# Rewrite of the layernorm + S4 + NF4 GLU kernel to three-product float32r matmuls, with activations, down weights and residuals spilled to DRAM and the SBUF/PSUM pools reshaped

A Trainium2 kernel in Tile, reviewed for correctness before it was run.

## The reference

~~~python
import numpy as np
import jax
import jax.numpy as jnp
def _softmax(x, axis=-1):
    return jax.nn.softmax(x, axis=axis)
def _gelu(x):
    return jax.nn.gelu(x, approximate=True)
def _silu(x):
    return jax.nn.silu(x)
def _sigmoid(x):
    return jax.nn.sigmoid(x)
def _layernorm(x, axis=-1, eps=1e-05):
    m = jnp.mean(x, axis=axis, keepdims=True)
    v = jnp.var(x, axis=axis, keepdims=True)
    return (x - m) / jnp.sqrt(v + eps)
def _scatter_add(tgt, idx, src, axis=0):
    return tgt.at[idx].add(src)
def _segment_sum(src, seg, n):
    return jax.ops.segment_sum(src, seg, n)
kernel_name = 'mk_prb_d1_jaxref_r8_c7faed'
def setup_inputs(seed: int=0):
    np.random.seed(seed)
    _w = jnp.asarray
    def _L0_attn_setup():
        import jax, jax.numpy as jnp
        import numpy as np
        N_STATE = 64
        SEQ_L = 512
        BATCH, HCH = (16, 64)
        DT_MIN, DT_MAX = (0.001, 0.1)
        def _make_DPLR_HiPPO(N):
            P = np.sqrt(1 + 2 * np.arange(N))
            A = P[:, None] * P[None, :]
            A = np.tril(A) - np.diag(np.arange(N))
            nhippo = -A
            p = 0.5 * np.sqrt(2 * np.arange(1, N + 1) + 1.0)
            q = 2 * p
            S = nhippo + p[:, None] * q[None, :]
            Lambda, V = np.linalg.eig(S)
            Vc = V.conj().T
            p_t = Vc @ p
            q_t = Vc @ q.conj()
            return (Lambda, p_t, q_t, Vc)
        def _ri(z):
            return np.stack([z.real, z.imag], axis=-1).astype(np.float32)
        def _cplx(x_ri):
            return x_ri[..., 0] + 1j * x_ri[..., 1]
        def _s4_kernel(Lambda, p, q, B, Ct, step, L):
            Omega = jnp.exp(-2j * jnp.pi * (jnp.arange(L) / L))
            g = 2.0 / step * ((1.0 - Omega) / (1.0 + Omega))
            c = 2.0 / (1.0 + Omega)
            denom = g[:, None] - Lambda[None, :]
            cauchy = lambda v: (v[None, :] / denom).sum(-1)
            k00 = cauchy(Ct.conj() * B)
            k01 = cauchy(Ct.conj() * p)
            k10 = cauchy(q.conj() * B)
            k11 = cauchy(q.conj() * p)
            at_roots = c * (k00 - k01 * (1.0 / (1.0 + k11)) * k10)
            return jnp.fft.ifft(at_roots, L).real
        key = jax.random.key(seed)
        k_u, k_ct, k_b, k_d, k_ls = jax.random.split(key, 5)
        Lambda, p, q, Vc = _make_DPLR_HiPPO(N_STATE)
        u = jax.random.normal(k_u, (BATCH, HCH, SEQ_L), dtype=jnp.float32)
        Ct_ri = jax.random.normal(k_ct, (1, N_STATE, 2), dtype=jnp.float32) / np.sqrt(N_STATE)
        Bp = jax.random.normal(k_b, (N_STATE, 1), dtype=jnp.float32) / np.sqrt(N_STATE)
        D = jax.random.uniform(k_d, (1,), dtype=jnp.float32)
        log_step = jax.random.uniform(k_ls, (1,), dtype=jnp.float32, minval=np.log(DT_MIN), maxval=np.log(DT_MAX))
        return {'u': u, 'Lambda_ri': jnp.asarray(_ri(Lambda)), 'p_ri': jnp.asarray(_ri(p)), 'q_ri': jnp.asarray(_ri(q)), 'Vc_ri': jnp.asarray(_ri(Vc)), 'Ct_ri': Ct_ri, 'Bp': Bp, 'D': D, 'log_step': log_step}
    _L0_attn_in = _L0_attn_setup()
    def _L0_ffn_setup():
        import jax, jax.numpy as jnp
        import numpy as np
        BLOCK = 64
        NF4_CODE = jnp.array([-1.0, -0.6961928009986877, -0.5250730514526367, -0.39491748809814453, -0.28444138169288635, -0.18477343022823334, -0.09105003625154495, 0.0, 0.07958029955625534, 0.16093020141124725, 0.24611230194568634, 0.33791524171829224, 0.44070982933044434, 0.5626170039176941, 0.7229568362236023, 1.0], dtype=jnp.float32)
        def dequant_nf4(q, absmax, shape):
            w = NF4_CODE[q.reshape(-1)]
            w = w.reshape(-1, BLOCK) * absmax[:, None]
            return w.reshape(shape)
        key = jax.random.key(seed)
        ks = jax.random.split(key, 7)
        HD, M = (512, 1792)
        nblk = HD * M // BLOCK
        x = jax.random.normal(ks[0], (2, 256, HD), dtype=jnp.float32)
        gate_q = jax.random.randint(ks[1], (M, HD), 0, 16, dtype=jnp.int32)
        up_q = jax.random.randint(ks[2], (M, HD), 0, 16, dtype=jnp.int32)
        down_q = jax.random.randint(ks[3], (HD, M), 0, 16, dtype=jnp.int32)
        gate_absmax = jax.random.uniform(ks[4], (nblk,), dtype=jnp.float32) * 0.05
        up_absmax = jax.random.uniform(ks[5], (nblk,), dtype=jnp.float32) * 0.05
        down_absmax = jax.random.uniform(ks[6], (nblk,), dtype=jnp.float32) * 0.05
        return {'x': x, 'gate_q': gate_q, 'gate_absmax': gate_absmax, 'up_q': up_q, 'up_absmax': up_absmax, 'down_q': down_q, 'down_absmax': down_absmax}
    _L0_ffn_in = _L0_ffn_setup()
    _d = {'L0_attn_u': _L0_attn_in['u'], 'L0_attn_Lambda_ri': _L0_attn_in['Lambda_ri'], 'L0_attn_p_ri': _L0_attn_in['p_ri'], 'L0_attn_q_ri': _L0_attn_in['q_ri'], 'L0_attn_Vc_ri': _L0_attn_in['Vc_ri'], 'L0_attn_Ct_ri': _L0_attn_in['Ct_ri'], 'L0_attn_Bp': _L0_attn_in['Bp'], 'L0_attn_D': _L0_attn_in['D'], 'L0_attn_log_step': _L0_attn_in['log_step'], 'L0_ffn_gate_q': _L0_ffn_in['gate_q'], 'L0_ffn_gate_absmax': _L0_ffn_in['gate_absmax'], 'L0_ffn_up_q': _L0_ffn_in['up_q'], 'L0_ffn_up_absmax': _L0_ffn_in['up_absmax'], 'L0_ffn_down_q': _L0_ffn_in['down_q'], 'L0_ffn_down_absmax': _L0_ffn_in['down_absmax']}
    _x0 = _d['L0_attn_u']
    _d['L0_attn_u'] = jax.random.normal(jax.random.fold_in(jax.random.key(seed), 1), (4, 512, 512), dtype=_x0.dtype)
    del _x0
    return _d
def reference(L0_attn_u, L0_attn_Lambda_ri, L0_attn_p_ri, L0_attn_q_ri, L0_attn_Vc_ri, L0_attn_Ct_ri, L0_attn_Bp, L0_attn_D, L0_attn_log_step, L0_ffn_gate_q, L0_ffn_gate_absmax, L0_ffn_up_q, L0_ffn_up_absmax, L0_ffn_down_q, L0_ffn_down_absmax):
    def _L0_attn_ref(u, Lambda_ri, p_ri, q_ri, Vc_ri, Ct_ri, Bp, D, log_step):
        import jax, jax.numpy as jnp
        import numpy as np
        N_STATE = 64
        SEQ_L = 512
        BATCH, HCH = (16, 64)
        DT_MIN, DT_MAX = (0.001, 0.1)
        def _make_DPLR_HiPPO(N):
            P = np.sqrt(1 + 2 * np.arange(N))
            A = P[:, None] * P[None, :]
            A = np.tril(A) - np.diag(np.arange(N))
            nhippo = -A
            p = 0.5 * np.sqrt(2 * np.arange(1, N + 1) + 1.0)
            q = 2 * p
            S = nhippo + p[:, None] * q[None, :]
            Lambda, V = np.linalg.eig(S)
            Vc = V.conj().T
            p_t = Vc @ p
            q_t = Vc @ q.conj()
            return (Lambda, p_t, q_t, Vc)
        def _ri(z):
            return np.stack([z.real, z.imag], axis=-1).astype(np.float32)
        def _cplx(x_ri):
            return x_ri[..., 0] + 1j * x_ri[..., 1]
        def _s4_kernel(Lambda, p, q, B, Ct, step, L):
            Omega = jnp.exp(-2j * jnp.pi * (jnp.arange(L) / L))
            g = 2.0 / step * ((1.0 - Omega) / (1.0 + Omega))
            c = 2.0 / (1.0 + Omega)
            denom = g[:, None] - Lambda[None, :]
            cauchy = lambda v: (v[None, :] / denom).sum(-1)
            k00 = cauchy(Ct.conj() * B)
            k01 = cauchy(Ct.conj() * p)
            k10 = cauchy(q.conj() * B)
            k11 = cauchy(q.conj() * p)
            at_roots = c * (k00 - k01 * (1.0 / (1.0 + k11)) * k10)
            return jnp.fft.ifft(at_roots, L).real
        L = u.shape[-1]
        Lambda = _cplx(Lambda_ri)
        p = _cplx(p_ri)
        q = _cplx(q_ri)
        Vc = _cplx(Vc_ri)
        Ct = _cplx(Ct_ri).reshape(-1)
        B = (Vc @ Bp.astype(Vc.dtype)).reshape(-1)
        step = jnp.exp(log_step)[0]
        K = _s4_kernel(Lambda, p, q, B, Ct, step, L).astype(u.dtype)
        n = 2 * L
        y = jnp.fft.irfft(jnp.fft.rfft(u, n=n) * jnp.fft.rfft(K, n=n), n=n)[..., :L]
        return y + D[0] * u
    def _L0_ffn_ref(x, gate_q, gate_absmax, up_q, up_absmax, down_q, down_absmax):
        import jax, jax.numpy as jnp
        import numpy as np
        BLOCK = 64
        NF4_CODE = jnp.array([-1.0, -0.6961928009986877, -0.5250730514526367, -0.39491748809814453, -0.28444138169288635, -0.18477343022823334, -0.09105003625154495, 0.0, 0.07958029955625534, 0.16093020141124725, 0.24611230194568634, 0.33791524171829224, 0.44070982933044434, 0.5626170039176941, 0.7229568362236023, 1.0], dtype=jnp.float32)
        def dequant_nf4(q, absmax, shape):
            w = NF4_CODE[q.reshape(-1)]
            w = w.reshape(-1, BLOCK) * absmax[:, None]
            return w.reshape(shape)
        HD = x.shape[-1]
        M = gate_q.shape[0]
        Wg = dequant_nf4(gate_q, gate_absmax, (M, HD))
        Wu = dequant_nf4(up_q, up_absmax, (M, HD))
        Wd = dequant_nf4(down_q, down_absmax, (HD, M))
        g = jnp.einsum('bsh,mh->bsm', x, Wg)
        u = jnp.einsum('bsh,mh->bsm', x, Wu)
        h = jax.nn.silu(g) * u
        return jnp.einsum('bsm,hm->bsh', h, Wd)
    x = L0_attn_u
    xn = _layernorm(x, axis=-1)
    x = x + _L0_attn_ref(xn, L0_attn_Lambda_ri, L0_attn_p_ri, L0_attn_q_ri, L0_attn_Vc_ri, L0_attn_Ct_ri, L0_attn_Bp, L0_attn_D, L0_attn_log_step) + _L0_ffn_ref(xn, L0_ffn_gate_q, L0_ffn_gate_absmax, L0_ffn_up_q, L0_ffn_up_absmax, L0_ffn_down_q, L0_ffn_down_absmax)
    return x
_drawn_inputs = setup_inputs
def setup_inputs(seed=0):
    import zlib
    import numpy as np
    out = dict(_drawn_inputs(seed))
    spreads = {}
    factors = {'L0_attn_Lambda_ri': 8.0,
     'L0_attn_p_ri': 8.0,
     'L0_attn_q_ri': 8.0,
     'L0_attn_Vc_ri': 8.0,
     'L0_attn_Ct_ri': 8.0,
     'L0_attn_Bp': 8.0,
     'L0_ffn_gate_absmax': 3.802,
     'L0_ffn_up_absmax': 3.832,
     'L0_ffn_down_absmax': 3.833}
    for name, (base, spread) in spreads.items():
        noise = np.random.default_rng([zlib.crc32(name.encode()), seed]).standard_normal(out[name].shape)
        drawn = base * np.exp(spread * noise) if base else spread * noise
        out[name] = jnp.asarray(drawn.astype(out[name].dtype))
    for name, factor in factors.items():
        out[name] = (out[name] * factor).astype(out[name].dtype)
    return out
~~~

## The kernel before

This version passed the check below.

~~~python
from contextlib import ExitStack
import concourse.bass as bass
import concourse.tile as tile
from concourse import mybir
from concourse.masks import make_identity
from concourse._compat import with_exitstack
F32 = mybir.dt.float32
I32 = mybir.dt.int32
AF = mybir.ActivationFunctionType
ALU = mybir.AluOpType
AX = mybir.AxisListType
PSUM = bass.MemoryType.PSUM
P = 128
NTOK = 2048
HD = 512
M = 1792
NS = 64
L = 512
NTB = NTOK // 512
NTT = NTOK // P
NMT = M // P
NC = HD // P
GROUPS = ((0, 1, 2, 3, 4), (5, 6, 7, 8, 9), (10, 11, 12, 13))
EPS = 1e-5
NF4_CODE = (
    -1.0, -0.6961928009986877, -0.5250730514526367, -0.39491748809814453,
    -0.28444138169288635, -0.18477343022823334, -0.09105003625154495, 0.0,
    0.07958029955625534, 0.16093020141124725, 0.24611230194568634, 0.33791524171829224,
    0.44070982933044434, 0.5626170039176941, 0.7229568362236023, 1.0,
)
CHORDS = (
    (0.30380722880363464, 1.1266505718231201), (0.1301555633544922, 0.12570476531982422),
    (0.09966795146465302, 0.014562472701072693), (0.09105003625154495, 0.0),
    (0.08134990185499191, -0.0017696022987365723), (0.0918029397726059, -0.029296517372131348),
    (0.12190717458724976, -0.16882604360580444), (0.2770431637763977, -1.2163453102111816),
)
LOG2E = 1.4426950408889634
LN2_HI = 0.693359375
LN2_LO = -2.12194440054690583e-4
ROUND = 12582912.0
EXP_C = (1 / 5040, 1 / 720, 1 / 120, 1 / 24, 1 / 6, 0.5, 1.0, 1.0)
@with_exitstack
def layernorm_s4_nf4_glu_kernel(
    ctx: ExitStack,
    tc: tile.TileContext,
    x: bass.AP,
    gate_q: bass.AP,
    up_q: bass.AP,
    down_q: bass.AP,
    gate_s: bass.AP,
    up_s: bass.AP,
    down_s: bass.AP,
    s4_cols: bass.AP,
    s4_row: bass.AP,
    trig: bass.AP,
    cos_col: bass.AP,
    dft: bass.AP,
    twist: bass.AP,
    out: bass.AP,
):
    nc = tc.nc
    V, S, G, T = nc.vector, nc.scalar, nc.gpsimd, nc.tensor
    const = ctx.enter_context(tc.tile_pool(name="const", bufs=1))
    work = ctx.enter_context(tc.tile_pool(name="work", bufs=2))
    ps_t = ctx.enter_context(tc.tile_pool(name="ps_t", bufs=2, space=PSUM))
    ps_gu = ctx.enter_context(tc.tile_pool(name="ps_gu", bufs=2, space=PSUM))
    ps_o = ctx.enter_context(tc.tile_pool(name="ps_o", bufs=2, space=PSUM))
    ident = const.tile([P, P], F32, tag="ident", name="ident")
    make_identity(nc, ident)
    xs = [const.tile([P, HD], F32, tag=f"x{t}", name=f"x{t}") for t in range(NTT)]
    xnT = [const.tile([P, NC, 512], F32, tag=f"xnT{b}", name=f"xnT{b}") for b in range(NTB)]
    def load_x(tb):
        for t in range(4 * tb, 4 * tb + 4):
            nc.sync.dma_start(xs[t], x[bass.ts(t, P), :])
    def norm(tb):
        stats = work.tile([P, 4, 6], F32, tag="stats", name=f"stats{tb}")
        mv = work.tile([P, 4, 2], F32, tag="mv", name=f"mv{tb}")
        for j in range(4):
            V.bn_stats(stats[:, j, :], xs[4 * tb + j])
            V.bn_aggr(mv[:, j, :], stats[:, j, :])
        ve = work.tile([P, 4], F32, tag="ve", name=f"ve{tb}")
        sd = work.tile([P, 4], F32, tag="sd", name=f"sd{tb}")
        r0 = work.tile([P, 4], F32, tag="r0", name=f"r0{tb}")
        nt = work.tile([P, 4], F32, tag="nt", name=f"nt{tb}")
        rstd = work.tile([P, 4], F32, tag="rstd", name=f"rstd{tb}")
        V.tensor_scalar(ve, mv[:, :, 1], EPS, None, ALU.add)
        S.activation(sd, ve, AF.Sqrt)
        V.reciprocal(r0, sd)
        V.tensor_tensor(nt, r0, r0, ALU.mult)
        V.tensor_tensor(nt, nt, ve, ALU.mult)
        V.tensor_scalar(nt, nt, -0.5, 1.5, ALU.mult, ALU.add)
        V.tensor_tensor(rstd, r0, nt, ALU.mult)
        for j in range(4):
            t = 4 * tb + j
            xn = work.tile([P, HD], F32, tag="xn", name=f"xn{t}")
            V.tensor_scalar(
                xn, xs[t], mv[:, j, 0:1], rstd[:, j : j + 1], ALU.subtract, ALU.mult
            )
            pt = ps_t.tile([P, NC, P], F32, tag="pt", name=f"pt{t}")
            for c in range(NC):
                T.transpose(pt[:, c, :], xn[:, bass.ts(c, P)], ident)
            S.copy(xnT[tb][:, :, bass.ts(j, P)], pt)
    def dequant(kind, m):
        src_q, src_s, bufs = {
            "g": (gate_q, gate_s, 2), "u": (up_q, up_s, 2), "d": (down_q, down_s, 6),
        }[kind]
        n = f"{kind}{m}"
        q = work.tile([P, 512], I32, tag="q", name=f"q_{n}", bufs=3)
        sc = work.tile([P, 512], F32, tag="sc", name=f"sc_{n}", bufs=3)
        nc.sync.dma_start(q, src_q[m])
        for h in range(2):
            nc.sync.dma_start(
                sc[bass.ts(h, 64), :],
                src_s[2 * m + h : 2 * m + h + 1, :].to_broadcast([64, 512]),
            )
        q7 = work.tile([P, 512], F32, tag="q7", name=f"q7_{n}", bufs=3)
        S.activation(q7, q, AF.Copy, bias=-7.0)
        v = work.tile([P, 8, 512], F32, tag="big", name=f"v_{n}")
        for j, i in enumerate((4, 3, 5, 2, 6, 1, 7, 0)):
            slope, off = CHORDS[i]
            sign = 1.0 if i > 3 else -1.0
            S.activation(
                v[:, j, :], q7, AF.Relu if j < 2 else AF.Copy,
                scale=sign * slope, bias=sign * off,
            )
        V.tensor_tensor(v[:, 0:4, :], v[:, 0:4, :], v[:, 4:8, :], ALU.max)
        V.tensor_tensor(v[:, 0:2, :], v[:, 0:2, :], v[:, 2:4, :], ALU.max)
        V.tensor_tensor(v[:, 0, :], v[:, 0, :], v[:, 1, :], ALU.subtract)
        w = work.tile([P, 512], F32, tag=f"w{kind}", name=f"w_{n}", bufs=bufs)
        G.tensor_tensor(w, v[:, 0, :], sc, ALU.mult)
        return w
    toep = const.tile([P, L], F32, tag="toep", name="toep")
    row = const.tile([P, 66], F32, tag="row", name="row")
    roots = {}
    def s4_roots():
        small = lambda k, name, dt=F32: const.tile([P, k], dt, tag=name, name=name)
        cols = small(136, "cols")
        ccol = small(4, "ccol")
        a = work.tile([P, 8, 512], F32, tag="big", name="s4a")
        nc.sync.dma_start(cols, s4_cols)
        nc.sync.dma_start(row, s4_row.to_broadcast([P, 66]))
        nc.sync.dma_start(ccol, cos_col)
        for j in range(2):
            nc.sync.dma_start(a[:, j, :], trig[j : j + 1, :].to_broadcast([P, 512]))
        ls = row[:, 65:66]
        k, r, y, step, tinv = (small(1, n) for n in ("e_k", "e_r", "e_y", "step", "tinv"))
        e2 = small(1, "e_2", I32)
        V.tensor_scalar(k, ls, LOG2E, ROUND, ALU.mult, ALU.add)
        V.tensor_scalar(k, k, ROUND, None, ALU.subtract)
        V.scalar_tensor_tensor(r, k, -LN2_HI, ls, ALU.mult, ALU.add)
        V.scalar_tensor_tensor(r, k, -LN2_LO, r, ALU.mult, ALU.add)
        V.tensor_scalar(y, r, EXP_C[0], EXP_C[1], ALU.mult, ALU.add)
        for coef in EXP_C[2:]:
            V.tensor_scalar(y, y, r, coef, ALU.mult, ALU.add)
        V.tensor_scalar(e2, k, 127.0, 8388608.0, ALU.add, ALU.mult)
        V.tensor_tensor(step, y, e2.bitcast(F32), ALU.mult)
        V.reciprocal(tinv, step)
        V.tensor_scalar(tinv, tinv, 2.0, None, ALU.mult)
        vb = const.tile([P, 2, NS], F32, tag="vb", name="vb")
        V.tensor_tensor(
            vb,
            cols[:, 8:136].rearrange("p (k r) -> p r k", r=2),
            row[:, 0:NS].unsqueeze(1).to_broadcast([P, 2, NS]),
            ALU.mult,
        )
        bp = const.tile([P, 2, 2], F32, tag="bp", name="bp")
        V.tensor_reduce(bp[:, 0, :], vb, AX.X, ALU.add)
        V.tensor_copy(bp[:, 1, :], cols[:, 2:4])
        u = const.tile([P, 2, 2, 2], F32, tag="u", name="u")
        for j in range(2):
            p1 = const.tile([P, 2, 2], F32, tag=f"p1{j}", name=f"p1{j}")
            p2 = const.tile([P, 2, 2], F32, tag=f"p2{j}", name=f"p2{j}")
            V.tensor_scalar(p1, bp, cols[:, 4 + 2 * j : 5 + 2 * j], None, ALU.mult)
            V.tensor_scalar(p2, bp, cols[:, 5 + 2 * j : 6 + 2 * j], None, ALU.mult)
            V.tensor_tensor(u[:, j, :, 0], p1[:, :, 0], p2[:, :, 1], ALU.add)
            V.tensor_tensor(u[:, j, :, 1], p1[:, :, 1], p2[:, :, 0], ALU.subtract)
        vv = const.tile([P, 4, 2], F32, tag="vv", name="vv")
        uf = u.rearrange("p a b r -> p (a b) r")
        V.tensor_copy(vv[0:NS], uf[0:NS])
        V.tensor_scalar(vv[NS:P, :, 0], uf[NS:P, :, 1], -1.0, None, ALU.mult)
        V.tensor_copy(vv[NS:P, :, 1], uf[NS:P, :, 0])
        nlam = small(2, "nlam")
        V.tensor_scalar(nlam, cols[:, 0:2], -1.0, None, ALU.mult)
        sn, cs, er, ei, t1, t2, rd, inv = (a[:, j, :] for j in range(8))
        V.tensor_scalar(er, cs, nlam[:, 0:1], None, ALU.mult)
        V.tensor_scalar(t1, sn, tinv, None, ALU.mult)
        V.scalar_tensor_tensor(ei, cs, nlam[:, 1:2], t1, ALU.mult, ALU.add)
        V.tensor_tensor(t2, er, er, ALU.mult)
        V.tensor_tensor(t1, ei, ei, ALU.mult)
        V.tensor_tensor(t2, t2, t1, ALU.add)
        V.reciprocal(rd, t2)
        V.tensor_tensor(inv[0:NS], er[0:NS], rd[0:NS], ALU.mult)
        V.scalar_tensor_tensor(inv[NS:P], ei[NS:P], -1.0, rd[NS:P], ALU.mult, ALU.mult)
        pss = ps_t.tile([P, 4, 8], F32, tag="pt", name="pss")
        for r4 in range(4):
            T.matmul(
                pss[:, r4, :], inv[:, bass.ts(r4, P)], vv.rearrange("p j r -> p (j r)"),
                start=True, stop=True,
            )
        ss = const.tile([P, 4, 8], F32, tag="ss", name="ss")
        V.tensor_copy(ss, pss)
        f = lambda i: ss[:, :, i]
        s00r, s00i, s01r, s01i, s10r, s10i, s11r, s11i = (f(i) for i in range(8))
        dr, di, nr, ni, w1, w2, rr, zr, zi, qr, qi, nqi = (
            small(4, n)
            for n in ("dr", "di", "nr", "ni", "w1", "w2", "rr", "zr", "zi", "qr", "qi", "nqi")
        )
        mul = lambda o, i0, i1: V.tensor_tensor(o, i0, i1, ALU.mult)
        add = lambda o, i0, i1: V.tensor_tensor(o, i0, i1, ALU.add)
        sub = lambda o, i0, i1: V.tensor_tensor(o, i0, i1, ALU.subtract)
        mul(dr, s11r, ccol)
        V.tensor_scalar(dr, dr, 1.0, None, ALU.add)
        mul(di, s11i, ccol)
        mul(nr, s01r, s10r)
        mul(w1, s01i, s10i)
        sub(nr, nr, w1)
        mul(ni, s01r, s10i)
        mul(w2, s01i, s10r)
        add(ni, ni, w2)
        mul(w1, dr, dr)
        mul(w2, di, di)
        add(rr, w1, w2)
        V.reciprocal(rr, rr)
        mul(rr, rr, ccol)
        mul(zr, nr, dr)
        mul(w1, ni, di)
        add(zr, zr, w1)
        mul(zr, zr, rr)
        mul(zi, ni, dr)
        mul(w2, nr, di)
        sub(zi, zi, w2)
        mul(zi, zi, rr)
        sub(qr, s00r, zr)
        sub(qi, s00i, zi)
        V.tensor_scalar(nqi, qi, -1.0, None, ALU.mult)
        roots.update(qr=qr, qi=qi, nqi=nqi)
    def s4_toeplitz():
        qr, qi, nqi = roots["qr"], roots["qi"], roots["nqi"]
        b = work.tile([P, 8, 512], F32, tag="big", name="s4b")
        nc.sync.dma_start(b[:, 0:4, 0:256], dft)
        nc.sync.dma_start(b[:, 4:6, :], twist)
        G.tensor_scalar(b[:, 0:4, 256:512], b[:, 0:4, 0:256], -1.0, None, ALU.mult)
        al, be, ar, ai = (b[:, j, :] for j in range(4, 8))
        for r4 in range(4):
            c = bass.ts(r4, P)
            o = slice(r4, r4 + 1)
            V.tensor_scalar(ar[:, c], al[:, c], qr[:, o], None, ALU.mult)
            V.scalar_tensor_tensor(ar[:, c], be[:, c], nqi[:, o], ar[:, c], ALU.mult, ALU.add)
            V.tensor_scalar(ai[:, c], al[:, c], qi[:, o], None, ALU.mult)
            V.scalar_tensor_tensor(ai[:, c], be[:, c], qr[:, o], ai[:, c], ALU.mult, ALU.add)
        pm = ps_t.tile([P, L], F32, tag="pt", name="pm")
        for jb in range(4):
            for r4 in range(4):
                for part, lhsT in enumerate((ar, ai)):
                    T.matmul(
                        pm[:, bass.ts(jb, P)],
                        lhsT[:, bass.ts(r4, P)],
                        b[:, r4, bass.ts((r4 * jb + part) % 4, P)],
                        start=(r4 == 0 and part == 0),
                        stop=(r4 == 3 and part == 1),
                    )
        V.tensor_copy(toep, pm)
        G.affine_select(
            out=toep[:, 0:P], in_=toep[:, 0:P], pattern=[[1, P]], compare_op=ALU.is_ge,
            fill=0.0, base=0, channel_multiplier=-1,
        )
        V.scalar_tensor_tensor(
            toep[:, 0:P], ident, row[:, 64:65], toep[:, 0:P], ALU.mult, ALU.add
        )
    def hidden(m, wg, wu):
        h = work.tile([P, NTOK], F32, tag="h", name=f"h{m}", bufs=6)
        for tb in range(NTB):
            if m == 0 and tb > 0:
                norm(tb)
            pg = ps_gu.tile([P, 512], F32, tag="pg", name=f"pg{m}_{tb}")
            pu = ps_gu.tile([P, 512], F32, tag="pu", name=f"pu{m}_{tb}")
            for ps, w in ((pg, wg), (pu, wu)):
                for c in range(NC):
                    T.matmul(
                        ps, w[:, bass.ts(c, P)], xnT[tb][:, c, :],
                        start=(c == 0), stop=(c == NC - 1),
                    )
            sg = work.tile([P, 512], F32, tag="sg", name=f"sg{m}_{tb}")
            S.activation(sg, pg, AF.Sigmoid)
            gs = work.tile([P, 512], F32, tag="gs", name=f"gs{m}_{tb}")
            V.tensor_tensor(gs, pg, sg, ALU.mult)
            V.tensor_tensor(h[:, bass.ts(tb, 512)], pu, gs, ALU.mult)
        return h
    def down(group, hs, wd):
        first, last = group is GROUPS[0], group is GROUPS[-1]
        for t in range(NTT):
            po = ps_o.tile([P, HD], F32, tag="po", name=f"po{group[0]}_{t}")
            if first:
                for i in range(NC):
                    T.matmul(
                        po[:, i * P : HD],
                        xnT[t // 4][:, i, bass.ts(t % 4, P)],
                        toep[:, 0 : HD - i * P],
                        start=(i == 0), stop=False,
                    )
            for m in group:
                T.matmul(
                    po, hs[m][:, bass.ts(t, P)], wd[m],
                    start=(not first and m == group[0]), stop=(m == group[-1]),
                )
            V.tensor_tensor(xs[t], xs[t], po, ALU.add)
            if last:
                nc.sync.dma_start(out[bass.ts(t, P), :], xs[t])
    load_x(0)
    wg, wu, wd, hs = {}, {}, {}, {}
    norm(0)
    wg[0], wu[0] = dequant("g", 0), dequant("u", 0)
    for tb in range(1, NTB):
        load_x(tb)
    for group in GROUPS:
        for m in group:
            if m + 1 < NMT:
                wg[m + 1], wu[m + 1] = dequant("g", m + 1), dequant("u", m + 1)
            hs[m] = hidden(m, wg[m], wu[m])
            wd[m] = dequant("d", m)
            if m == 1:
                s4_roots()
            if m == 2:
                s4_toeplitz()
        down(group, hs, wd)
def _layouts(a):
    import numpy as np
    def gu_q(q):
        return np.asarray(q).reshape(NMT, P, NC, P).transpose(0, 3, 2, 1).reshape(NMT, P, 512)
    def gu_s(s):
        return (
            np.asarray(s).reshape(NMT, P, NC, 2).transpose(0, 3, 2, 1).reshape(2 * NMT, 512)
        )
    lam, p, q, vc, ct = (
        np.asarray(a[f"L0_attn_{n}_ri"]) for n in ("Lambda", "p", "q", "Vc", "Ct")
    )
    state = np.concatenate(
        [lam, p, ct.reshape(NS, 2), q, vc.reshape(NS, 2 * NS)], axis=1
    )
    row = [np.asarray(a[f"L0_attn_{n}"]).reshape(-1) for n in ("Bp", "D", "log_step")]
    lr = 4 * np.arange(P)[:, None] + np.arange(4)[None, :]
    half = np.pi * lr / L
    th = 2 * np.pi * ((lr[:, :, None] * np.arange(P)) % L) / L
    tw = np.pi * ((lr[:, :, None] * (1 - 2 * np.arange(P))) % (2 * L)) / L
    f = np.float32
    return {
        "x": np.asarray(a["L0_attn_u"]).reshape(NTOK, HD),
        "gate_q": gu_q(a["L0_ffn_gate_q"]),
        "up_q": gu_q(a["L0_ffn_up_q"]),
        "down_q": np.asarray(a["L0_ffn_down_q"]).reshape(HD, NMT, P).transpose(1, 2, 0),
        "gate_s": gu_s(a["L0_ffn_gate_absmax"]),
        "up_s": gu_s(a["L0_ffn_up_absmax"]),
        "down_s": np.asarray(a["L0_ffn_down_absmax"]).reshape(HD, 2 * NMT).transpose(1, 0),
        "s4_cols": np.tile(state, (2, 1)),
        "s4_row": np.concatenate(row)[None, :],
        "trig": np.stack([np.sin(half), np.cos(half)]).transpose(0, 2, 1).reshape(2, L).astype(f),
        "cos_col": np.cos(half).astype(f),
        "dft": np.concatenate([np.cos(th), -np.sin(th)], axis=2).astype(f),
        "twist": (np.stack([np.cos(tw), np.sin(tw)], axis=1) / L).reshape(P, 2, 512).astype(f),
    }
def kernel(**inputs):
    import numpy as np
    import concourse.bacc as bacc
    from concourse.bass_utils import run_bass_kernel_spmd as run
    nc = bacc.Bacc("TRN2", target_bir_lowering=False, num_devices=1)
    arrays, args = {}, []
    for name, v in _layouts(inputs).items():
        v = np.ascontiguousarray(v)
        arrays[f"in_{name}_dram"] = v
        args.append(
            nc.dram_tensor(
                f"in_{name}_dram", v.shape, mybir.dt.from_np(v.dtype), kind="ExternalInput"
            ).ap()
        )
    args.append(nc.dram_tensor("out_dram", (NTOK, HD), F32, kind="ExternalOutput").ap())
    with tile.TileContext(nc) as tc:
        layernorm_s4_nf4_glu_kernel(tc, *args)
    r = run(nc, [arrays], core_ids=[0])
    return r.results[0]["out_dram"].reshape(4, 512, HD)
~~~

## The change

The rewrite replaces plain fp32 matmuls with float32r ones. It splits each operand into a high part, a low part and a scaled difference, so that three products, recombined as (LAM + 1)·r1 − r2, keep close to fp32 accuracy. The SBUF this needs comes from turning the resident `xs`, `h` and down-weight tiles into short-lived rotating tiles and spilling hidden activations, split down weights and partial residuals to DRAM. All PSUM use moves to one pool of four two-bank tiles, and the down projection accumulates all 14 hidden blocks of a token block in a single pass. Silu replaces the sigmoid and multiply.

~~~diff
--- before.py
+++ after.py
@@ -5,8 +5,9 @@
 from concourse.masks import make_identity
 from concourse._compat import with_exitstack
 F32 = mybir.dt.float32
 I32 = mybir.dt.int32
+F32R = mybir.dt.float32r
 AF = mybir.ActivationFunctionType
 ALU = mybir.AluOpType
 AX = mybir.AxisListType
 PSUM = bass.MemoryType.PSUM
@@ -19,9 +20,9 @@
 NTB = NTOK // 512
 NTT = NTOK // P
 NMT = M // P
 NC = HD // P
-GROUPS = ((0, 1, 2, 3, 4), (5, 6, 7, 8, 9), (10, 11, 12, 13))
+CHUNKS = ((0, 1, 2, 3), (4, 5, 6), (7, 8, 9), (10, 11, 12, 13))
 EPS = 1e-5
 NF4_CODE = (
     -1.0, -0.6961928009986877, -0.5250730514526367, -0.39491748809814453,
     -0.28444138169288635, -0.18477343022823334, -0.09105003625154495, 0.0,
@@ -33,8 +34,10 @@
     (0.09966795146465302, 0.014562472701072693), (0.09105003625154495, 0.0),
     (0.08134990185499191, -0.0017696022987365723), (0.0918029397726059, -0.029296517372131348),
     (0.12190717458724976, -0.16882604360580444), (0.2770431637763977, -1.2163453102111816),
 )
+TRIM = 1.0 - 2.0 ** -13
+LAM = 4096.0
 LOG2E = 1.4426950408889634
 LN2_HI = 0.693359375
 LN2_LO = -2.12194440054690583e-4
 ROUND = 12582912.0
@@ -61,17 +64,22 @@
     nc = tc.nc
     V, S, G, T = nc.vector, nc.scalar, nc.gpsimd, nc.tensor
     const = ctx.enter_context(tc.tile_pool(name="const", bufs=1))
     work = ctx.enter_context(tc.tile_pool(name="work", bufs=2))
-    ps_t = ctx.enter_context(tc.tile_pool(name="ps_t", bufs=2, space=PSUM))
-    ps_gu = ctx.enter_context(tc.tile_pool(name="ps_gu", bufs=2, space=PSUM))
-    ps_o = ctx.enter_context(tc.tile_pool(name="ps_o", bufs=2, space=PSUM))
+    psum = ctx.enter_context(tc.tile_pool(name="psum", bufs=4, space=PSUM))
+    def bank2(name):
+        return psum.tile([P, 2, 512], F32, tag="ps", name=name)
+    f = lambda ap: ap.bitcast(F32)
+    h_dram = [[tc.dram_tile([P, 512], F32, name=f"hd{m}_{b}") for b in range(NTB)] for m in range(NMT)]
+    wd_dram = [tc.dram_tile([P, 3, 512], F32, name=f"wdd{m}") for m in range(NMT)]
+    res_dram = [tc.dram_tile([P, HD], F32, name=f"rd{t}") for t in range(NTT)]
     ident = const.tile([P, P], F32, tag="ident", name="ident")
     make_identity(nc, ident)
-    xs = [const.tile([P, HD], F32, tag=f"x{t}", name=f"x{t}") for t in range(NTT)]
-    xnT = [const.tile([P, NC, 512], F32, tag=f"xnT{b}", name=f"xnT{b}") for b in range(NTB)]
+    xs = {}
+    xT = []
     def load_x(tb):
         for t in range(4 * tb, 4 * tb + 4):
+            xs[t] = work.tile([P, HD], F32, tag="tk", name=f"x{t}", bufs=8)
             nc.sync.dma_start(xs[t], x[bass.ts(t, P), :])
     def norm(tb):
         stats = work.tile([P, 4, 6], F32, tag="stats", name=f"stats{tb}")
         mv = work.tile([P, 4, 2], F32, tag="mv", name=f"mv{tb}")
@@ -89,60 +97,73 @@
         V.tensor_tensor(nt, r0, r0, ALU.mult)
         V.tensor_tensor(nt, nt, ve, ALU.mult)
         V.tensor_scalar(nt, nt, -0.5, 1.5, ALU.mult, ALU.add)
         V.tensor_tensor(rstd, r0, nt, ALU.mult)
-        for j in range(4):
-            t = 4 * tb + j
-            xn = work.tile([P, HD], F32, tag="xn", name=f"xn{t}")
-            V.tensor_scalar(
-                xn, xs[t], mv[:, j, 0:1], rstd[:, j : j + 1], ALU.subtract, ALU.mult
-            )
-            pt = ps_t.tile([P, NC, P], F32, tag="pt", name=f"pt{t}")
-            for c in range(NC):
-                T.transpose(pt[:, c, :], xn[:, bass.ts(c, P)], ident)
-            S.copy(xnT[tb][:, :, bass.ts(j, P)], pt)
+        xh, xl, xd = (
+            work.tile([P, NC, 512], F32R, tag="xp", name=f"x{k}T{tb}", bufs=12) for k in "hld"
+        )
+        xT.append((xh, xl, xd))
+        for jj in range(2):
+            pt = bank2(f"pt{tb}_{jj}")
+            for i in range(2):
+                j = 2 * jj + i
+                t = 4 * tb + j
+                xn = work.tile([P, HD], F32, tag="tk", name=f"xn{t}", bufs=8)
+                V.tensor_scalar(
+                    xn, xs[t], mv[:, j, 0:1], rstd[:, j : j + 1], ALU.subtract, ALU.mult
+                )
+                for c in range(NC):
+                    T.transpose(pt[:, i, bass.ts(c, P)], xn[:, bass.ts(c, P)], ident)
+                o = (slice(None), slice(None), bass.ts(j, P))
+                pc = pt[:, i, :].rearrange("p (c q) -> p c q", c=NC)
+                S.activation(xh[o], pc, AF.Copy, scale=TRIM)
+                V.tensor_tensor(xl[o], pc, f(xh[o]), ALU.subtract)
+        V.scalar_tensor_tensor(xd, f(xl), -LAM, f(xh), ALU.mult, ALU.add)
     def dequant(kind, m):
-        src_q, src_s, bufs = {
-            "g": (gate_q, gate_s, 2), "u": (up_q, up_s, 2), "d": (down_q, down_s, 6),
-        }[kind]
+        src_q, src_s = {"g": (gate_q, gate_s), "u": (up_q, up_s), "d": (down_q, down_s)}[kind]
         n = f"{kind}{m}"
-        q = work.tile([P, 512], I32, tag="q", name=f"q_{n}", bufs=3)
-        sc = work.tile([P, 512], F32, tag="sc", name=f"sc_{n}", bufs=3)
+        q = work.tile([P, 512], I32, tag="q", name=f"q_{n}")
+        sc = work.tile([P, 512], F32, tag="sc", name=f"sc_{n}")
         nc.sync.dma_start(q, src_q[m])
         for h in range(2):
             nc.sync.dma_start(
                 sc[bass.ts(h, 64), :],
                 src_s[2 * m + h : 2 * m + h + 1, :].to_broadcast([64, 512]),
             )
-        q7 = work.tile([P, 512], F32, tag="q7", name=f"q7_{n}", bufs=3)
+        q7 = work.tile([P, 512], F32, tag="q7", name=f"q7_{n}")
         S.activation(q7, q, AF.Copy, bias=-7.0)
-        v = work.tile([P, 8, 512], F32, tag="big", name=f"v_{n}")
+        va, vb = (work.tile([P, 4, 512], F32, tag="v", name=f"v{k}_{n}", bufs=3) for k in "ab")
         for j, i in enumerate((4, 3, 5, 2, 6, 1, 7, 0)):
             slope, off = CHORDS[i]
             sign = 1.0 if i > 3 else -1.0
             S.activation(
-                v[:, j, :], q7, AF.Relu if j < 2 else AF.Copy,
+                (va, vb)[j // 4][:, j % 4, :], q7, AF.Relu if j < 2 else AF.Copy,
                 scale=sign * slope, bias=sign * off,
             )
-        V.tensor_tensor(v[:, 0:4, :], v[:, 0:4, :], v[:, 4:8, :], ALU.max)
-        V.tensor_tensor(v[:, 0:2, :], v[:, 0:2, :], v[:, 2:4, :], ALU.max)
-        V.tensor_tensor(v[:, 0, :], v[:, 0, :], v[:, 1, :], ALU.subtract)
-        w = work.tile([P, 512], F32, tag=f"w{kind}", name=f"w_{n}", bufs=bufs)
-        G.tensor_tensor(w, v[:, 0, :], sc, ALU.mult)
-        return w
-    toep = const.tile([P, L], F32, tag="toep", name="toep")
+        V.tensor_tensor(va, va, vb, ALU.max)
+        V.tensor_tensor(va[:, 0:2, :], va[:, 0:2, :], va[:, 2:4, :], ALU.max)
+        V.tensor_tensor(va[:, 0, :], va[:, 0, :], va[:, 1, :], ALU.subtract)
+        w = work.tile([P, 512], F32, tag="w", name=f"w_{n}")
+        G.tensor_tensor(w, va[:, 0, :], sc, ALU.mult)
+        return split_w(w, n)
+    def split_w(w, n):
+        wp = work.tile([P, 3, 512], F32R, tag="wp", name=f"wp_{n}", bufs=5)
+        S.activation(wp[:, 0, :], w, AF.Copy, scale=TRIM / LAM)
+        V.scalar_tensor_tensor(wp[:, 1, :], f(wp[:, 0, :]), -LAM, w, ALU.mult, ALU.add)
+        G.tensor_tensor(wp[:, 2, :], f(wp[:, 0, :]), f(wp[:, 1, :]), ALU.subtract)
+        return wp
     row = const.tile([P, 66], F32, tag="row", name="row")
     roots = {}
     def s4_roots():
         small = lambda k, name, dt=F32: const.tile([P, k], dt, tag=name, name=name)
         cols = small(136, "cols")
         ccol = small(4, "ccol")
-        a = work.tile([P, 8, 512], F32, tag="big", name="s4a")
+        a0, a1 = (work.tile([P, 4, 512], F32, tag="v", name=f"s4a{k}", bufs=3) for k in range(2))
         nc.sync.dma_start(cols, s4_cols)
         nc.sync.dma_start(row, s4_row.to_broadcast([P, 66]))
         nc.sync.dma_start(ccol, cos_col)
         for j in range(2):
-            nc.sync.dma_start(a[:, j, :], trig[j : j + 1, :].to_broadcast([P, 512]))
+            nc.sync.dma_start(a0[:, j, :], trig[j : j + 1, :].to_broadcast([P, 512]))
         ls = row[:, 65:66]
         k, r, y, step, tinv = (small(1, n) for n in ("e_k", "e_r", "e_y", "step", "tinv"))
         e2 = small(1, "e_2", I32)
         V.tensor_scalar(k, ls, LOG2E, ROUND, ALU.mult, ALU.add)
@@ -180,9 +201,9 @@
         V.tensor_scalar(vv[NS:P, :, 0], uf[NS:P, :, 1], -1.0, None, ALU.mult)
         V.tensor_copy(vv[NS:P, :, 1], uf[NS:P, :, 0])
         nlam = small(2, "nlam")
         V.tensor_scalar(nlam, cols[:, 0:2], -1.0, None, ALU.mult)
-        sn, cs, er, ei, t1, t2, rd, inv = (a[:, j, :] for j in range(8))
+        sn, cs, er, ei, t1, t2, rd, inv = (a[:, j, :] for a in (a0, a1) for j in range(4))
         V.tensor_scalar(er, cs, nlam[:, 0:1], None, ALU.mult)
         V.tensor_scalar(t1, sn, tinv, None, ALU.mult)
         V.scalar_tensor_tensor(ei, cs, nlam[:, 1:2], t1, ALU.mult, ALU.add)
         V.tensor_tensor(t2, er, er, ALU.mult)
@@ -190,18 +211,17 @@
         V.tensor_tensor(t2, t2, t1, ALU.add)
         V.reciprocal(rd, t2)
         V.tensor_tensor(inv[0:NS], er[0:NS], rd[0:NS], ALU.mult)
         V.scalar_tensor_tensor(inv[NS:P], ei[NS:P], -1.0, rd[NS:P], ALU.mult, ALU.mult)
-        pss = ps_t.tile([P, 4, 8], F32, tag="pt", name="pss")
+        pss = bank2("pss")[:, 0, 0:32].rearrange("p (r k) -> p r k", r=4)
         for r4 in range(4):
             T.matmul(
                 pss[:, r4, :], inv[:, bass.ts(r4, P)], vv.rearrange("p j r -> p (j r)"),
                 start=True, stop=True,
             )
         ss = const.tile([P, 4, 8], F32, tag="ss", name="ss")
         V.tensor_copy(ss, pss)
-        f = lambda i: ss[:, :, i]
-        s00r, s00i, s01r, s01i, s10r, s10i, s11r, s11i = (f(i) for i in range(8))
+        s00r, s00i, s01r, s01i, s10r, s10i, s11r, s11i = (ss[:, :, i] for i in range(8))
         dr, di, nr, ni, w1, w2, rr, zr, zi, qr, qi, nqi = (
             small(4, n)
             for n in ("dr", "di", "nr", "ni", "w1", "w2", "rr", "zr", "zi", "qr", "qi", "nqi")
         )
@@ -235,21 +255,21 @@
         V.tensor_scalar(nqi, qi, -1.0, None, ALU.mult)
         roots.update(qr=qr, qi=qi, nqi=nqi)
     def s4_toeplitz():
         qr, qi, nqi = roots["qr"], roots["qi"], roots["nqi"]
-        b = work.tile([P, 8, 512], F32, tag="big", name="s4b")
+        b, b1 = (work.tile([P, 4, 512], F32, tag="v", name=f"s4b{k}", bufs=3) for k in range(2))
         nc.sync.dma_start(b[:, 0:4, 0:256], dft)
-        nc.sync.dma_start(b[:, 4:6, :], twist)
+        nc.sync.dma_start(b1[:, 0:2, :], twist)
         G.tensor_scalar(b[:, 0:4, 256:512], b[:, 0:4, 0:256], -1.0, None, ALU.mult)
-        al, be, ar, ai = (b[:, j, :] for j in range(4, 8))
+        al, be, ar, ai = (b1[:, j, :] for j in range(4))
         for r4 in range(4):
             c = bass.ts(r4, P)
             o = slice(r4, r4 + 1)
             V.tensor_scalar(ar[:, c], al[:, c], qr[:, o], None, ALU.mult)
             V.scalar_tensor_tensor(ar[:, c], be[:, c], nqi[:, o], ar[:, c], ALU.mult, ALU.add)
             V.tensor_scalar(ai[:, c], al[:, c], qi[:, o], None, ALU.mult)
             V.scalar_tensor_tensor(ai[:, c], be[:, c], qr[:, o], ai[:, c], ALU.mult, ALU.add)
-        pm = ps_t.tile([P, L], F32, tag="pt", name="pm")
+        pm = bank2("pm")[:, 0, :]
         for jb in range(4):
             for r4 in range(4):
                 for part, lhsT in enumerate((ar, ai)):
                     T.matmul(
@@ -258,72 +278,120 @@
                         b[:, r4, bass.ts((r4 * jb + part) % 4, P)],
                         start=(r4 == 0 and part == 0),
                         stop=(r4 == 3 and part == 1),
                     )
+        toep = work.tile([P, L], F32, tag="w", name="toep")
         V.tensor_copy(toep, pm)
         G.affine_select(
             out=toep[:, 0:P], in_=toep[:, 0:P], pattern=[[1, P]], compare_op=ALU.is_ge,
             fill=0.0, base=0, channel_multiplier=-1,
         )
         V.scalar_tensor_tensor(
             toep[:, 0:P], ident, row[:, 64:65], toep[:, 0:P], ALU.mult, ALU.add
         )
+        return split_w(toep, "toep")
     def hidden(m, wg, wu):
-        h = work.tile([P, NTOK], F32, tag="h", name=f"h{m}", bufs=6)
         for tb in range(NTB):
             if m == 0 and tb > 0:
                 norm(tb)
-            pg = ps_gu.tile([P, 512], F32, tag="pg", name=f"pg{m}_{tb}")
-            pu = ps_gu.tile([P, 512], F32, tag="pu", name=f"pu{m}_{tb}")
-            for ps, w in ((pg, wg), (pu, wu)):
-                for c in range(NC):
-                    T.matmul(
-                        ps, w[:, bass.ts(c, P)], xnT[tb][:, c, :],
-                        start=(c == 0), stop=(c == NC - 1),
-                    )
+            xh, xl, xd = xT[tb]
+            r2, r1 = bank2(f"r2_{m}_{tb}"), bank2(f"r1_{m}_{tb}")
+            for o, terms in ((r2, ((2, xd),)), (r1, ((0, xh), (1, xl)))):
+                for k, w in enumerate((wg, wu)):
+                    for c in range(NC):
+                        for i, (part, xp) in enumerate(terms):
+                            T.matmul(
+                                o[:, k, :], w[:, part, bass.ts(c, P)], xp[:, c, :],
+                                start=(c == 0 and i == 0),
+                                stop=(c == NC - 1 and i == len(terms) - 1),
+                            )
+            c2 = work.tile([P, 2, 512], F32, tag="c2", name=f"c2_{m}_{tb}")
+            S.copy(c2, r2)
+            gu = work.tile([P, 2, 512], F32, tag="gu", name=f"gu{m}_{tb}")
+            V.scalar_tensor_tensor(gu, r1, LAM + 1.0, c2, ALU.mult, ALU.subtract)
             sg = work.tile([P, 512], F32, tag="sg", name=f"sg{m}_{tb}")
-            S.activation(sg, pg, AF.Sigmoid)
-            gs = work.tile([P, 512], F32, tag="gs", name=f"gs{m}_{tb}")
-            V.tensor_tensor(gs, pg, sg, ALU.mult)
-            V.tensor_tensor(h[:, bass.ts(tb, 512)], pu, gs, ALU.mult)
-        return h
-    def down(group, hs, wd):
-        first, last = group is GROUPS[0], group is GROUPS[-1]
-        for t in range(NTT):
-            po = ps_o.tile([P, HD], F32, tag="po", name=f"po{group[0]}_{t}")
-            if first:
+            S.activation(sg, gu[:, 0, :], AF.Silu)
+            h = work.tile([P, 512], F32, tag="tk", name=f"h{m}_{tb}", bufs=8)
+            V.tensor_tensor(h, gu[:, 1, :], sg, ALU.mult)
+            nc.sync.dma_start(h_dram[m][tb], h)
+    def conv(tb, toep):
+        xh, xl, xd = xT[tb]
+        for j in range(4):
+            t = 4 * tb + j
+            xr = work.tile([P, HD], F32, tag="tk", name=f"xr{t}", bufs=8)
+            nc.sync.dma_start(xr, x[bass.ts(t, P), :])
+            po = bank2(f"pc{t}")
+            for k, terms in ((1, ((2, xd),)), (0, ((0, xh), (1, xl)))):
                 for i in range(NC):
-                    T.matmul(
-                        po[:, i * P : HD],
-                        xnT[t // 4][:, i, bass.ts(t % 4, P)],
-                        toep[:, 0 : HD - i * P],
-                        start=(i == 0), stop=False,
-                    )
-            for m in group:
-                T.matmul(
-                    po, hs[m][:, bass.ts(t, P)], wd[m],
-                    start=(not first and m == group[0]), stop=(m == group[-1]),
+                    for n, (part, xp) in enumerate(terms):
+                        T.matmul(
+                            po[:, k, i * P : HD], xp[:, i, bass.ts(j, P)],
+                            toep[:, part, 0 : HD - i * P],
+                            start=(i == 0 and n == 0),
+                            stop=(i == NC - 1 and n == len(terms) - 1),
+                        )
+            join(po, xr, f"{t}")
+            nc.sync.dma_start(res_dram[t], xr)
+    def join(po, xr, n):
+        c2 = work.tile([P, HD], F32, tag="c2", name=f"cc{n}")
+        S.copy(c2, po[:, 1, :])
+        G.tensor_tensor(c2, xr, c2, ALU.subtract)
+        V.scalar_tensor_tensor(xr, po[:, 0, :], LAM + 1.0, c2, ALU.mult, ALU.add)
+    def down(tb, wd):
+        po = [bank2(f"po{4 * tb + j}") for j in range(4)]
+        for chunk in CHUNKS:
+            hp = {}
+            for m in chunk:
+                h = work.tile([P, 512], F32, tag="tk", name=f"hl{m}_{tb}", bufs=8)
+                nc.sync.dma_start(h, h_dram[m][tb])
+                hp[m] = work.tile([P, 3, 512], F32R, tag="wp", name=f"hp{m}_{tb}", bufs=5)
+                S.activation(hp[m][:, 0, :], h, AF.Copy, scale=TRIM)
+                G.tensor_tensor(hp[m][:, 1, :], h, f(hp[m][:, 0, :]), ALU.subtract)
+                V.scalar_tensor_tensor(
+                    hp[m][:, 2, :], f(hp[m][:, 1, :]), -LAM, f(hp[m][:, 0, :]), ALU.mult, ALU.add
                 )
-            V.tensor_tensor(xs[t], xs[t], po, ALU.add)
-            if last:
-                nc.sync.dma_start(out[bass.ts(t, P), :], xs[t])
+            for j in range(4):
+                for m in chunk:
+                    first, last = m == 0, m == NMT - 1
+                    for part in range(3):
+                        T.matmul(
+                            po[j][:, part // 2, :], hp[m][:, part, bass.ts(j, P)], wd(m, part),
+                            start=(first and part != 1), stop=(last and part != 0),
+                        )
+        for j in range(4):
+            t = 4 * tb + j
+            xr = work.tile([P, HD], F32, tag="tk", name=f"xo{t}", bufs=8)
+            nc.sync.dma_start(xr, res_dram[t])
+            join(po[j], xr, f"o{t}")
+            nc.sync.dma_start(out[bass.ts(t, P), :], xr)
     load_x(0)
-    wg, wu, wd, hs = {}, {}, {}, {}
+    wg, wu = {}, {}
     norm(0)
     wg[0], wu[0] = dequant("g", 0), dequant("u", 0)
     for tb in range(1, NTB):
         load_x(tb)
-    for group in GROUPS:
-        for m in group:
-            if m + 1 < NMT:
-                wg[m + 1], wu[m + 1] = dequant("g", m + 1), dequant("u", m + 1)
-            hs[m] = hidden(m, wg[m], wu[m])
-            wd[m] = dequant("d", m)
-            if m == 1:
-                s4_roots()
-            if m == 2:
-                s4_toeplitz()
-        down(group, hs, wd)
+    for m in range(NMT):
+        if m + 1 < NMT:
+            wg[m + 1], wu[m + 1] = dequant("g", m + 1), dequant("u", m + 1)
+        hidden(m, wg[m], wu[m])
+        nc.sync.dma_start(wd_dram[m], f(dequant("d", m)))
+        if m == 1:
+            s4_roots()
+        if m == 2:
+            toep = s4_toeplitz()
+        if 3 <= m < 7:
+            conv(m - 3, toep)
+    wdt = []
+    for i in range((3 * NMT + 3) // 4):
+        wt = work.tile([P, NC, 512], F32R, tag="xp", name=f"wdt{i}", bufs=12)
+        for k in range(4):
+            m, part = divmod(4 * i + k, 3)
+            if m < NMT:
+                nc.sync.dma_start(f(wt[:, k, :]), wd_dram[m][:, part, :])
+        wdt.append(wt)
+    wd = lambda m, part: wdt[(3 * m + part) // 4][:, (3 * m + part) % 4, :]
+    for tb in range(NTB):
+        down(tb, wd)
 def _layouts(a):
     import numpy as np
     def gu_q(q):
         return np.asarray(q).reshape(NMT, P, NC, P).transpose(0, 3, 2, 1).reshape(NMT, P, 512)
~~~

## The check

The check is the build for the chip, then a run in the instruction-level simulator with its race detector on. The run must end, and the outputs must be finite and agree with the reference within bounds. The ways it can end:

A. it passes
B. a data race: two accesses to the same memory (SBUF, PSUM or DRAM) that nothing orders, a PSUM bank conflict among them
C. a semaphore race: a wait that different increments can meet, or an increment or clear that is not ordered with a wait and can change what the wait sees
D. deadlock or hang: instructions wait on each other for ever, whether the build finds the cycle, the simulator stops, or the run times out
E. NaN or inf turns up in an output or on the way
F. wrong values: finite, but they differ from the reference by more than the check allows
G. a read of memory that was never written or still holds another tile's data, or an access out of bounds
H. the build refuses the kernel: no space, an operand or instruction that the hardware rules do not allow, or a check of the builder such as low-precision accumulation
I. the chip stops the program with an error

## The review, before the run

**Slots, tag by tag.** A slot is taken at a tile's first write and freed after its last access. Tiles of one tag take slots in code order. If straight program order fits the slots, reordering cannot deadlock, so each tag is walked in program order.

- `ps`: 4 slots of 2 banks, all 8 banks. `norm` holds one, `hidden` two (`r2`, `r1`), `conv` one, and `down` exactly four. Fits.
- `wp`, 5 slots: the worst point is m = 3, with `toep` plus g3, u3, g4 and u4, which is 5. `down` holds at most 4 per chunk. Fits exactly.
- `xp`, 12 slots: `xT` takes 3 × 4 = 12. After the last `hidden`, the 11 `wdt` tiles reuse them. Fits.
- `v`, 3 slots: pairs only. `q`, `sc`, `q7`, `w`, `c2`, `gu` and `sg` hold one or two at a time. Fits.
- `tk`, 8 slots, shared by `x{t}`, `xn{t}`, `h…`, `hl…`, `xr…` and `xo…`. This is the doubtful one.

**`tk` in code order.**
- `load_x(0)` writes x0–x3. `norm(0)` writes xn0–xn3 and ends the life of all eight tiles.
- `for tb in range(1, NTB): load_x(tb)` then writes x4–x15, which is 12 tiles.
- None of these is finished until `V.tensor_scalar(xn, xs[t], …)` in `norm(1)` to `norm(3)`. Those calls run inside `hidden(0, …)` under `if m == 0 and tb > 0`.
- x4–x11 fill all 8 slots, so x12's load needs one of them freed.
- Freeing x4 needs the write of xn4. That is itself a `tk` tile, and it is ordered after x12–x15 and after `h0_0`.
- x12 therefore waits for x4's release, x4 for xn4, and xn4 for a slot behind x12.
- Relaxing the order within the tag would not help once x4–x11 are resident. xn4 would still need a ninth slot, and `bn_stats` frees nothing because the later subtract still reads x.

In the old kernel `xs` were 16 separate const tiles, so loading early was harmless. The preload loop was kept while its storage shrank to 8 shared slots. This place deserves the least trust.

**SBUF space.** In KiB per partition: tk 16, xp 96, q/sc/q7 12, v 24, w 4, wp 30, c2 8, gu 8, sg 4, which is 202. Constants and statistics add about 3.4. The total is about 205.4, against the roughly 208 usable that the Trainium skill's SBUF page gives. It fits narrowly.

**Algebra.** With x = a + b and w = LAM·w0 + w1, r1 = w0·a + w1·b and r2 = (w0 − w1)(a − LAM·b). Then (LAM + 1)·r1 − r2 = x·w exactly. Rounding in the difference operands is scaled down by about 4096. `join` computes xr − c2 + 4097·po0, which has the right sign.

**PSUM accumulation.** `r2` and `r1` use one bank per `k`, with one start and one stop each. In `conv`, i = 0 covers all 512 columns with start, and later i add on a suffix. In `down`, parts 0 and 1 share bank 0: part 0 of m = 0 starts it and part 1 of m = 13 stops it. Part 2 has bank 1 to itself. Safe.

**Operand rules.** `scalar_tensor_tensor(gu, r1, …, c2)` takes one PSUM input. GpSimd operands are all in SBUF. Both matmul operands are float32r. The DMA into `f(wt[:, k, :])` avoids a casting DMA on the sync queue. A builder rule that a float32r operand must come from a rounding producer could object to those `wt` loads. That doubt is small and would come up after scheduling.

**DRAM round trips.** `h_dram`, `wd_dram` and `res_dram` are framework-tracked tiles, each written once in full before it is read. `wdt[10]` fills only two of its four parts, and `wd(13, 2)` maps to index 41, the second of them. No unwritten read.

**Indexing.** `conv(m - 3, toep)` covers tb 0–3 for m = 3–6, after `toep` exists and after `norm(3)`.

Chances: A 3%, B 1%, C 0.5%, D 85%, E 0.5%, F 2%, G 1%, H 6%, I 1%.

Forecast: D.

## The result

The version deadlocked.

~~~text
DeadlockException: Deadlock detected!
Tile x12_294 (needed by I-295, InstDMACopy from kernel.py::82) is waiting for a slot of tag 'tk' of pool 'work' (bufs=8); all of that tag's slots are held by x10_290, x11_292, x4_278, x5_280, x6_282, x7_284, x8_286, x9_288.
Tile wp_u2_749 (needed by I-750, InstActivation from kernel.py::150) is waiting for a slot of tag 'wp' of pool 'work' (bufs=5); all of that tag's slots are held by wp_g0_248, wp_g1_324, wp_g2_723, wp_u0_274, wp_u1_350.
Tile sc_d2_1220 (needed by I-1222, InstDMACopy from kernel.py::128) is waiting for a slot of tag 'sc' of pool 'work' (bufs=2); all of that tag's slots are held by sc_g3_1028, sc_u3_1054.
Tile q7_g4_1313 (needed by I-1314, InstActivation from kernel.py::133) is waiting for a slot of tag 'q7' of pool 'work' (bufs=2); all of that tag's slots are held by q7_d2_1224, q7_u3_1058.
Tile q_d3_1500 (needed by I-1502, InstDMACopy from kernel.py::126) is waiting for a slot of tag 'q' of pool 'work' (bufs=2); all of that tag's slots are held by q_g4_1308, q_u4_1334.
Tile w_g3_1047 (needed by I-1048, InstTensorTensor from kernel.py::146) is waiting for a slot of tag 'w' of pool 'work' (bufs=2); all of that tag's slots are held by w_d1_913, w_u2_747.
Tile vb_u3_1061 (needed by I-1066, InstActivation from kernel.py::138) is waiting for a slot of tag 'v' of pool 'work' (bufs=3); all of that tag's slots are held by s4a1_923, va_g3_1034, va_u3_1060.
If the tiles on a line above must be live at the same time, raise bufs= for their tag or give some of them another tag.
  line 444, in kernel: with tile.TileContext(nc) as tc:
~~~

## The repair

A later version passed the same check. Against the failing version:

~~~diff
--- before.py
+++ after.py
@@ -78,7 +78,7 @@
     xT = []
     def load_x(tb):
         for t in range(4 * tb, 4 * tb + 4):
-            xs[t] = work.tile([P, HD], F32, tag="tk", name=f"x{t}", bufs=8)
+            xs[t] = work.tile([P, HD], F32, tag="xt", name=f"x{t}", bufs=4)
             nc.sync.dma_start(xs[t], x[bass.ts(t, P), :])
     def norm(tb):
         stats = work.tile([P, 4, 6], F32, tag="stats", name=f"stats{tb}")
@@ -107,7 +107,7 @@
             for i in range(2):
                 j = 2 * jj + i
                 t = 4 * tb + j
-                xn = work.tile([P, HD], F32, tag="tk", name=f"xn{t}", bufs=8)
+                xn = work.tile([P, HD], F32, tag="tk", name=f"xn{t}", bufs=4)
                 V.tensor_scalar(
                     xn, xs[t], mv[:, j, 0:1], rstd[:, j : j + 1], ALU.subtract, ALU.mult
                 )
@@ -292,6 +292,7 @@
     def hidden(m, wg, wu):
         for tb in range(NTB):
             if m == 0 and tb > 0:
+                load_x(tb)
                 norm(tb)
             xh, xl, xd = xT[tb]
             r2, r1 = bank2(f"r2_{m}_{tb}"), bank2(f"r1_{m}_{tb}")
@@ -310,14 +311,14 @@
             V.scalar_tensor_tensor(gu, r1, LAM + 1.0, c2, ALU.mult, ALU.subtract)
             sg = work.tile([P, 512], F32, tag="sg", name=f"sg{m}_{tb}")
             S.activation(sg, gu[:, 0, :], AF.Silu)
-            h = work.tile([P, 512], F32, tag="tk", name=f"h{m}_{tb}", bufs=8)
+            h = work.tile([P, 512], F32, tag="tk", name=f"h{m}_{tb}", bufs=4)
             V.tensor_tensor(h, gu[:, 1, :], sg, ALU.mult)
             nc.sync.dma_start(h_dram[m][tb], h)
     def conv(tb, toep):
         xh, xl, xd = xT[tb]
         for j in range(4):
             t = 4 * tb + j
-            xr = work.tile([P, HD], F32, tag="tk", name=f"xr{t}", bufs=8)
+            xr = work.tile([P, HD], F32, tag="xt", name=f"xr{t}", bufs=4)
             nc.sync.dma_start(xr, x[bass.ts(t, P), :])
             po = bank2(f"pc{t}")
             for k, terms in ((1, ((2, xd),)), (0, ((0, xh), (1, xl)))):
@@ -341,7 +342,7 @@
         for chunk in CHUNKS:
             hp = {}
             for m in chunk:
-                h = work.tile([P, 512], F32, tag="tk", name=f"hl{m}_{tb}", bufs=8)
+                h = work.tile([P, 512], F32, tag="tk", name=f"hl{m}_{tb}", bufs=4)
                 nc.sync.dma_start(h, h_dram[m][tb])
                 hp[m] = work.tile([P, 3, 512], F32R, tag="wp", name=f"hp{m}_{tb}", bufs=5)
                 S.activation(hp[m][:, 0, :], h, AF.Copy, scale=TRIM)
@@ -359,7 +360,7 @@
                         )
         for j in range(4):
             t = 4 * tb + j
-            xr = work.tile([P, HD], F32, tag="tk", name=f"xo{t}", bufs=8)
+            xr = work.tile([P, HD], F32, tag="xt", name=f"xo{t}", bufs=4)
             nc.sync.dma_start(xr, res_dram[t])
             join(po[j], xr, f"o{t}")
             nc.sync.dma_start(out[bass.ts(t, P), :], xr)
@@ -367,8 +368,6 @@
     wg, wu = {}, {}
     norm(0)
     wg[0], wu[0] = dequant("g", 0), dequant("u", 0)
-    for tb in range(1, NTB):
-        load_x(tb)
     for m in range(NMT):
         if m + 1 < NMT:
             wg[m + 1], wu[m + 1] = dequant("g", m + 1), dequant("u", m + 1)
~~~

## Which parts matter

Each of these was run through the same check:

- only the part of the repair at lines 81 to 81 (from `xs[t] = work.tile([P, HD], F32, tag="tk", name=f"x{t}", bufs=8)`) of the failing version: was refused by the build ("ValueError: Not enough space for pool "work" with 210.5625 kb per partition, max_allocated=0 in MemoryType.SB. There was 205.0625 kb per partition left /   Pool allocated at kernel.py:67 /   line 445, in kernel: layernorm_s4_nf4_glu_kernel(tc, *args)")
- only the part of the repair at lines 110 to 110 (from `xn = work.tile([P, HD], F32, tag="tk", name=f"xn{t}", bufs=8)`) of the failing version: was refused by the build ("AssertionError: In a pool, same tags must have the same bufs, align_bytes and offset, but bufs 4 != 8 or align_bytes 32 != 32 or offset None != None for tk /   line 445, in kernel: layernorm_s4_nf4_glu_kernel(tc, *args) /   line 368, in layernorm_s4_nf4_glu_kernel: norm(0)")
- only the part of the repair at lines 295 to 313 (from `norm(tb)`) of the failing version: was refused by the build ("AssertionError: In a pool, same tags must have the same bufs, align_bytes and offset, but bufs 4 != 8 or align_bytes 32 != 32 or offset None != None for tk /   line 446, in kernel: layernorm_s4_nf4_glu_kernel(tc, *args) /   line 376, in layernorm_s4_nf4_glu_kernel: hidden(m, wg[m], wu[m])")
- only the part of the repair at lines 320 to 320 (from `xr = work.tile([P, HD], F32, tag="tk", name=f"xr{t}", bufs=8)`) of the failing version: was refused by the build ("ValueError: Not enough space for pool "work" with 210.5625 kb per partition, max_allocated=0 in MemoryType.SB. There was 205.0625 kb per partition left /   Pool allocated at kernel.py:67 /   line 445, in kernel: layernorm_s4_nf4_glu_kernel(tc, *args)")
- only the part of the repair at lines 344 to 344 (from `h = work.tile([P, 512], F32, tag="tk", name=f"hl{m}_{tb}", bufs=8)`) of the failing version: was refused by the build ("AssertionError: In a pool, same tags must have the same bufs, align_bytes and offset, but bufs 4 != 8 or align_bytes 32 != 32 or offset None != None for tk /   line 445, in kernel: layernorm_s4_nf4_glu_kernel(tc, *args) /   line 393, in layernorm_s4_nf4_glu_kernel: down(tb, wd)")
- the repair without its part at lines 81 to 81 (from `xs[t] = work.tile([P, HD], F32, tag="tk", name=f"x{t}", bufs=8)`) of the failing version: was refused by the build ("AssertionError: In a pool, same tags must have the same bufs, align_bytes and offset, but bufs 4 != 8 or align_bytes 32 != 32 or offset None != None for tk /   line 444, in kernel: layernorm_s4_nf4_glu_kernel(tc, *args) /   line 369, in layernorm_s4_nf4_glu_kernel: norm(0)")

## Why

**The fault.** The preload loop `for tb in range(1, NTB): load_x(tb)` stayed where it was. Its storage changed from 16 separate const tiles to `xs[t] = work.tile([P, HD], F32, tag="tk", name=f"x{t}", bufs=8)`. The normalised tiles `xn` and the hidden tiles `h` share that tag.

**Code order in `tk`.**
- x0–x3 come from `load_x(0)`, then xn0–xn3 from `norm(0)`. All eight are finished there.
- The preload loop then writes x4–x15, twelve tiles.
- `hidden(0, …)` follows. It writes h0_0 in trip tb = 0, then calls `norm(1)` in trip tb = 1, which writes xn4.

x4–x11 come first and fill the eight slots. x12 is next in code order and waits for one of them. x4 is released only after `V.tensor_scalar(xn, xs[t], …)` has written xn4. xn4 stands later in the same tag, behind x12–x15 and h0_0. So x12 waits for x4, x4 waits for xn4, and xn4 waits behind x12. The message's first line shows exactly this: `x12_294` waits and x4–x11 hold.

**The other lines of the message follow from the first.**
- `wp`: order is g0, u0, g1, u1, d0, g2, u2. d0 was spilled to DRAM and freed, and g2 took a slot. u2 then waits for g0 or u0, which `hidden(0)` still needs in trips tb = 1 to 3.
- `w`: w_u2 and w_d1 come before w_g3. w_u2 cannot be split without wp_u2, and wp_d1 is behind wp_u2.
- `sc`, `q7`, `q` and `v` back up behind these. s4a1 also waits for its matmuls into `pss`, whose PSUM tile comes after those of `hidden(1)`.

None of these tags was given more slots by the repair, and the repaired version passed.

**The repair.** It does two things, and together they are a cure.
- x tiles get their own tag, `tag="xt"` with `bufs=4`, exactly one `load_x` batch. xn4 no longer queues behind an x tile.
- The preload loop is deleted and `load_x(tb)` goes directly before `norm(tb)`. Each batch is loaded after the previous batch's last reader in code order.

The `bufs=4` edits on `xn`, `h` and `hl`, and the moves of `xr` and `xo` to `xt`, do not break the cycle. They serve space and the rule that one tag has one `bufs`; whether `xr` and `xo` had to leave `tk` was not run. Line 81 alone was refused because `work` needed 210.5625 kb with 205.0625 left; that is 8 KiB over the failing version's 202.5625. Halving `tk` pays for it. The runs of lines 110, 295–313 and 344 alone, and of the repair without line 81, stopped on `bufs 4 != 8`.

Raising `bufs` of `tk` instead, as the message suggests, would need 13 slots (x4–x15 and one for h0_0, then xn4). That is 212.5625 kb and does not fit (not run).

**Not settled.** Every partial run shown stopped in an earlier build check, so none reached the scheduler. By the ordering argument either half would remove the cycle: moving the loads while leaving everything on `tk` with eight slots (at most four x plus four xn live), or the separate tag with the early loop kept, provided later work is scheduled past the waiting loads, as it was past x12 here. Both are not run.

## On a chip

No program reaches the chip: the exception is raised while leaving `with tile.TileContext(nc) as tc:`, before anything runs. With slots taken in code order the cycle is nonetheless real for these eight slots, since x4–x11 must all stay resident until their `xn` is written and no slot is left for one. This rests on the code and the tool message.

## The review in hindsight

The forecast was right, and so was the place. The deciding step was walking `tk` in code order across functions: twelve preloaded x tiles against eight slots, with the only release (`xn4`) queued in the same tag behind x12. The message's first line matches it tile for tile, including the absence of x0–x3 from the holders.

The SBUF count also held. The review's 202 KiB plus statistics agrees with the 202.5625 kb implied by the refused partial repair, which added 8 KiB and asked for 210.5625.

The verdict on `wp`, "Fits exactly", looks contradicted by the message's second line, but it is not. That wait is downstream of the stalled `hidden(0)`, and the repaired version passed with `bufs=5` unchanged. The doubt about DMA loads into float32r `wt` tiles is closed as well: the repaired version keeps those lines and passed.

## What to carry to other kernels

When resident tiles become rotating ones, look again at every loop that loads ahead: count the tiles it writes before the first of them can be released by its last reader, against the tag's `bufs`. If the instruction that frees a tile must itself first write a tile of the same tag, that tile needs a slot too, and it queues behind all earlier ones. In a deadlock message with many lines, sort the waiters by code order and start from the one whose holders do not depend on another line. Check the free space before raising `bufs`: here a four-slot tag added without shrinking another was refused.
